# Five-phase stack of attention, wide attention, time mixing and MLP layers

A Trainium2 kernel in raw Bass, and a series of changes to it. Each change is traced through the code, then its result is given.

The kernel takes 16 batches of 256 tokens through five phases, each reading one DRAM activation and writing the next. Within a phase `pipeline` runs stages such as `front`, `scan` and `tail` on successive batches in one turn; the first and last turns are peeled and the rest stand in a `Fori` of two turns a trip. Five instruction queues work side by side: PE multiplies and transposes into eight PSUM banks, DVE, ACTE and POOL compute, and DMAs are issued from queues such as SP and POOL. Order between queues comes from semaphores: `did` and `moved` add counts under a lane and step name, and `need` turns such a name, with a batch lag, into a wait. `ring` does the same for buffers that are used in rotation.

## The inputs

The reference program's inputs, by name, type and shape:

~~~text
x: float32 [16, 256, 512]
ctx_2048: float32 [16, 256, 512]
mask_BxS2_bf1: bool [16, 256]
L0_xattn_Wq: float32 [512, 512]
L0_xattn_Wk: float32 [512, 512]
L0_xattn_Wv: float32 [512, 512]
L0_xattn_Wo: float32 [512, 512]
L0_xattn_ln_gamma: float32 [512]
L0_xattn_ln_beta: float32 [512]
L0_xattn_gate: float32 [1]
L1_xattn_w_q: float32 [512, 512]
L1_xattn_w_k: float32 [512, 512]
L1_xattn_w_v: float32 [512, 512]
L1_xattn_w_o: float32 [512, 512]
L1_xattn_alpha: float32 []
L2_xattn_ln1_w: float32 [512]
L2_xattn_ln1_b: float32 [512]
L2_xattn_ln2_w: float32 [512]
L2_xattn_ln2_b: float32 [512]
L2_xattn_maa_x: float32 [512]
L2_xattn_maa_w1: float32 [512, 160]
L2_xattn_maa_w2: float32 [5, 32, 512]
L2_xattn_maa_stack: float32 [1, 5, 512]
L2_xattn_time_decay: float32 [512]
L2_xattn_td_w1: float32 [512, 64]
L2_xattn_td_w2: float32 [64, 512]
L2_xattn_u: float32 [32, 16, 1]
L2_xattn_Wr: float32 [512, 512]
L2_xattn_Wk: float32 [512, 512]
L2_xattn_Wv: float32 [512, 512]
L2_xattn_Wg: float32 [512, 512]
L2_xattn_Wo: float32 [512, 512]
L2_xattn_gn_w: float32 [512]
L2_xattn_gn_b: float32 [512]
L2_xattn_ffn_maa_k: float32 [512]
L2_xattn_ffn_maa_r: float32 [512]
L2_xattn_Wfk: float32 [512, 512]
L2_xattn_Wfr: float32 [512, 512]
L2_xattn_Wfv: float32 [512, 512]
L3_xattn_ln1_w: float32 [512]
L3_xattn_ln1_b: float32 [512]
L3_xattn_q_w: float32 [512, 512]
L3_xattn_q_b: float32 [512]
L3_xattn_k_w: float32 [512, 512]
L3_xattn_k_b: float32 [512]
L3_xattn_v_w: float32 [512, 512]
L3_xattn_v_b: float32 [512]
L3_xattn_cproj_w: float32 [512, 512]
L3_xattn_cproj_b: float32 [512]
L3_xattn_ln2_w: float32 [512]
L3_xattn_ln2_b: float32 [512]
L3_xattn_fc_w: float32 [512, 2048]
L3_xattn_fc_b: float32 [2048]
L3_xattn_proj_w: float32 [2048, 512]
L3_xattn_proj_b: float32 [512]
~~~

## The kernel

This version passes the check below. Parts that the changes do not touch are left out, as marked.

~~~python
from contextlib import ExitStack
import numpy as np
import concourse.bass as bass
from concourse import mybir
F32 = mybir.dt.float32
F32R = mybir.dt.float32r
U8 = mybir.dt.uint8
ALU = mybir.AluOpType
ACT = mybir.ActivationFunctionType
AX = mybir.AxisListType
P = 128
B = 16
T = 256
NT = T // P
D = 512
KC = D // P
H = 16
HD = D // H
RH = 32
RS = D // RH
GH = P // RS
DM = 32
NMIX = 5
DD = 64
INNER = 4 * D
NI = INNER // P
EPS = 1e-5
FMAX = 3.4028235e38
JH = 4
class Batch:
    def __init__(self, u, c):
        self.u, self.c = u, c
        self.par = c % 2
    def times(self, n, plus=0):
        return self.u * (2 * n) + (self.c * n + plus)
    def half(self, n, plus=0):
        return self.u * n + ((self.c // 2) * n + plus)
    def back(self, lag):
        return Batch(self.u, self.c - lag)
    def exists(self):
        return not isinstance(self.u, int) or 0 <= 2 * self.u + self.c
class Steps:
    def __init__(self, nc, ctx, seen):
        self.nc, self.ctx, self.seen, self.found, self.sems, self.waited = nc, ctx, seen, {}, {}, {}
        self.base, self.free = {}, []
        self.names = {id(nc.tensor): "pe", id(nc.vector): "dve", id(nc.scalar): "act",
                      id(nc.gpsimd): "pool", id(nc.sync): "sp"}
    def sem(self, *key):
        if key not in self.sems:
            reuse = self.free and key[0] != "held" and not self.software(key)
            self.sems[key], self.base[key] = (self.free.pop(0) if reuse else
                                              (self.ctx.enter_context(self.nc.semaphore("_".join(map(str, key)))), 0))
        return self.sems[key]
    def software(self, key):
        return key[1] == "dma" and key[2] in ("st", "stackQ", "stackK")
# ... lines 56 to 63 left out
class Lane:
    def __init__(self, steps, name, b):
        self.s, self.name, self.b, self.par, self.n = steps, name, b, b.par, {}
    def did(self, eng, ins, *names):
        key = (self.name, self.s.names[id(eng)])
        self.n[key] = self.n.get(key, 0) + 1
        ins.then_inc(self.s.sem(*key), 1)
        for step in names:
            self.s.found[(self.name, step)] = (key, self.n[key])
    def moved(self, ins, step):
        key = (self.name, "dma", step)
        self.n[key] = self.n.get(key, 0) + 16
        ins.then_inc(self.s.sem(*key, self.par), 16)
        self.s.found[(self.name, step)] = (key, None)
# ... lines 78 to 82 left out
    def end(self):
        for key, n in self.n.items():
            self.s.found[key] = n
    def need(self, eng, *steps, lag=0, of=None):
        lane = of or self.name
        for step in steps:
            b = Batch(0, 0) if lane.endswith("setup") else self.b.back(lag)
            if not b.exists():
                continue
            assert b.c >= 0
            key, count = self.s.seen.get((lane, step), ((lane, "pe"), 1))
            per = self.s.seen.get(key, 1)
            full = key if count is not None else (*key, b.par)
            sem = self.s.sem(*full)
            base = self.s.base[full]
            if count is None:
                value, const = b.half(per, base + per), base + (b.c // 2) * per + per
            else:
                value, const = b.times(per, base + count), base + b.c * per + count
            known = (id(eng), sem.name if hasattr(sem, "name") else id(sem))
            if self.s.waited.get(known, -10 ** 9) >= const:
                continue
            self.s.waited[known] = const
            eng.wait_ge(sem, value)
            if eng in (self.s.nc.sync, self.s.nc.gpsimd):
                self.hold(eng)
    def hold(self, eng):
        eng.sem_inc(self.s.sem("held", self.s.names[id(eng)]), 1)
    def ring(self, eng, step, n, depth, total):
        if n >= depth:
            self.need(eng, f"{step}{n - depth}")
        else:
            self.need(eng, f"{step}{n - depth + total}", lag=1)
def pipeline(nc, steps, lanes, stages):
    K = len(stages)
    peel = K + (B - K) % 2
    def turn(u, c):
        steps.waited = {}
        work = []
        for k, stage in enumerate(stages):
            b = Batch(u, c - k)
            if isinstance(u, int) and not 0 <= c - k < B:
                continue
            lane = Lane(steps, lanes[k], b)
            work.append([stage(lane), lane, 0, max(steps.seen.get((lanes[k], "yields"), 1), 1)])
        while work:
            w = min(work, key=lambda w: w[2] / w[3])
            try:
                next(w[0])
                w[2] += 1
            except StopIteration:
                steps.found[(w[1].name, "yields")] = w[2]
                w[1].end()
                work.remove(w)
    for t in range(peel):
        turn(0, t)
    with nc.Fori(0, (B - peel) // 2) as u:
        turn(u, peel)
        turn(u, peel + 1)
    for t in range(B, B + K - 1):
        turn(0, t)
def program(nc, d, seen):
    PE, DVE, ACTE, POOL, SP = nc.tensor, nc.vector, nc.scalar, nc.gpsimd, nc.sync
    top = ExitStack()
    steps = Steps(nc, top, seen)
    with top:
        def tile(ctx, name, shape, dt=F32):
            return ctx.enter_context(nc.sbuf_tensor(name, shape, dt))
        def pair(ctx, name, shape):
            return [tile(ctx, f"{name}_{part}", shape, F32R) for part in ("hi", "lo")]
        def both(ctx, make, name, *a):
            return [make(ctx, f"{name}{i}", *a) for i in range(2)]
        banks = [top.enter_context(nc.psum_tensor(f"bank{i}", [P, 512], F32)) for i in range(8)]
        ident = tile(top, "ident", [P, P])
        headsum = tile(top, "headsum", [P, GH])
        mhalf = tile(top, "mhalf", [P, RH * NT])
        def setup_done(S, *engines):
            S.end()
            for e in engines:
                for step in [k[1] for k in steps.found if k[0] == S.name and isinstance(steps.found[k], tuple)]:
                    S.need(e, step, of=S.name)
        S = Lane(steps, "const_setup", Batch(0, 0))
        S.did(POOL, POOL.memset(ident[:, :], 0.0), "zero")
        S.need(POOL, "zero", of="const_setup")
        S.did(POOL, POOL.affine_select(out=ident[:, :], in_=ident[:, :], compare_op=ALU.not_equal, fill=1.0,
                                       base=0, pattern=[[-1, P]], channel_multiplier=1), "ident")
        S.did(POOL, POOL.memset(mhalf[:, :], -0.5), "mhalf")
        S.did(POOL, POOL.memset(headsum[:, :], 1.0), "ones")
        S.need(POOL, "ones", of="const_setup")
# ... lines 172 to 184 left out
        def parts(pr, *idx):
            return [t[idx] for t in pr]
        def load_weights(ctx, S, names, scales={}):
            out = []
            tmp = ExitStack()
            stage = [tmp.enter_context(nc.sbuf_tensor(f"{S.name}_stage{i}", [P, KC * D], F32, side="right"))
                     for i in range(2)]
            for i, (name, src) in enumerate(names):
                rows, cols = src.shape
                c = rows // min(rows, P)
                w = pair(ctx, f"w_{name}", [min(rows, P), c, cols])
                st = stage[i % 2][0:min(rows, P), 0:c * cols].rearrange("p (c n) -> p c n", c=c)
                if i >= 2:
                    S.need(SP, f"lo{i - 2}", of=S.name)
                S.slot(SP.dma_start(st, src.rearrange("(c p) n -> p c n", p=min(rows, P))), f"load{i}", f"stage{i % 2}")
                S.need(ACTE, f"load{i}", of=S.name)
                f = scales.get(name, 1.0)
                S.did(ACTE, ACTE.activation(w[0][:, :, :], st, ACT.Copy, scale=f), f"hi{i}")
                S.need(DVE, f"hi{i}", f"load{i}", of=S.name)
                S.did(DVE, DVE.scalar_tensor_tensor(w[1][:, :, :], st, f, w[0][:, :, :].bitcast(F32), ALU.mult, ALU.subtract), f"lo{i}")
                out.append(w)
            tmp.close()
            return out
        def columns(ctx, S, name, key=None):
            src = d[name]
            n = src.shape[0] // P
            t = tile(ctx, f"c_{name}", [P, n])
            with nc.allow_non_contiguous_dma(reason="a vector of features, once"):
                S.moved(SP.dma_start(t[:, :], src.rearrange("(c p) -> p c", p=P)), "vectors")
            return t
        def rows(ctx, S, name):
            n = d[name].shape[0]
            t = tile(ctx, f"r_{name}", [P, n])
            S.moved(SP.dma_start(t[:, :], d[name].rearrange("(a n) -> a n", a=1).broadcast_to([P, n])), "vectors")
            return t
        def norm_steps(L, x, xn, st, src):
            stats, agg, rstd = st
            L.need(DVE, src)
            L.need(DVE, "pow", "norm1", lag=1)
# ... lines 224 to 241 left out
        def norm_tiles(ctx, name):
            return (tile(ctx, f"{name}_stats", [P, NT, 6]), tile(ctx, f"{name}_agg", [P, NT, 2]),
                    tile(ctx, f"{name}_rstd", [P, NT]))
        def xpose(L, x, bank, c2, name):
            for c in range(2):
                for t in range(NT):
                    ins = PE.transpose(bank[:, c * T + t * P:c * T + (t + 1) * P],
                                       x[:, t, (2 * c2 + c) * P:(2 * c2 + c + 1) * P], ident[:, :])
            L.did(PE, ins, name)
        def split(L, full, pr, name, free=None):
            if free:
                L.need(ACTE, free, lag=1)
            L.did(ACTE, ACTE.activation(pr[0][:], full, ACT.Copy), f"{name}_hi")
            L.need(POOL, f"{name}_hi")
            L.did(POOL, POOL.tensor_tensor(pr[1][:], full, pr[0][:].bitcast(F32), ALU.subtract), f"{name}_lo")
# ... lines 257 to 261 left out
        def chunk2(t, c2):
            return t[:, 2 * c2:2 * c2 + 2, :]
        def as2(bank, n=T):
            return bank[:, 0:2 * n].rearrange("p (c t) -> p c t", c=2)
        def proj_T(bank, w, xT, c2):
            for c in range(2):
                m = 2 * c2 + c
# ... lines 269 to 271 left out
            return ins
        def proj_N(bank, w, xT, t, k0=0, kn=KC, **kw):
            return product(bank[:, :],
                           [(parts(xT, slice(None), k, slice(t * P, (t + 1) * P)), parts(w, slice(None), k, slice(None)))
                            for k in range(k0, k0 + kn)], **kw)
        def tokens(ap, b):
            return ap[bass.ds(b.times(T), T), :].rearrange("(t p) f -> p t f", p=P)
        def attention(ph, x_in, x_out, first):
            ctx = ExitStack()
            with ctx:
                S = Lane(steps, f"{ph}setup", Batch(0, 0))
                PREPARE, FRONT, HEADS, OUT = [f"{ph}{i}" for i in range(4)]
# ... lines 284 to 311 left out
                V = both(ctx, tile, f"{ph}_V", [P, NT, D])
                m8 = both(ctx, tile, f"{ph}_m8", [P, T], U8)
                mb = both(ctx, tile, f"{ph}_mb", [P, T])
                NS = 4
# ... lines 316 to 324 left out
                NF = 8
# ... lines 326 to 340 left out
                def front(L):
# ... lines 342 to 356 left out
                    use, later = [0], []
                    def bank():
                        n = use[0]
                        use[0] += 1
                        L.ring(PE, "ev", n, 2, NF)
                        return n, fb[n % 2]
# ... lines 363 to 421 left out
                    def values(src, xT):
                        for t in range(NT):
                            n, bk = bank()
                            L.need(PE, f"{src}_lo")
                            for half in range(2):
                                ins = proj_N(bk, wv, xT, t, 2 * half, 2, first=half == 0, last=half == 1)
                                if half == 0:
                                    yield
                            L.did(PE, ins, f"mmV{t}")
                            L.need(DVE, f"mmV{t}")
                            L.need(DVE, f"av{H - 1}", lag=2, of=HEADS)
                            if first:
                                L.did(DVE, DVE.tensor_copy(V[par][:, t, :], bk[:, :]), f"ev{n}", "V")
                            else:
                                L.did(DVE, DVE.tensor_tensor(V[par][:, t, :], bk[:, :], vb[:, :], ALU.add), f"ev{n}", "V")
                            yield
                    Q = lambda *a: features("Q", wq, *a, QKp, (0, 0, 1), None if first else qb)
                    K = lambda *a: features("K", wk, *a, QKp, (0, 1, 0), None if first else kb)
# ... lines 440 to 454 left out
                def heads(L):
                    q, k, v = Qs[L.par], Ks[L.par], V[L.par]
                    def scores(h):
                        L.need(PE, "stackQ", "stackK", of=FRONT)
                        L.ring(PE, "smin", h, 2, H)
                        for t in range(NT):
                            ins = PE.matmul(sb[h % 2][:, t * T:(t + 1) * T], q[:, h, t * P:(t + 1) * P], k[:, h, :],
                                            start=True, stop=True)
                        L.did(PE, ins, f"qk{h}")
                    def softmax(h):
                        L.need(DVE, f"qk{h}")
                        L.need(DVE, "mask1", of=FRONT)
                        L.ring(DVE, "tr", h, NS, H)
                        if h == 0:
                            L.need(DVE, f"exp{H - 1}_1", lag=1)
                        L.hold(DVE)
                        for t in range(NT):
                            L.did(DVE, DVE.tensor_tensor_reduce(
                                out=sm[h % NS][:, t, :], in0=sb[h % 2][:, t * T:(t + 1) * T], in1=mb[L.par][:, :], scale=1.0,
                                scalar=FMAX, op0=ALU.add, op1=ALU.min, accum_out=smin[:, t, h:h + 1]), f"min{h}_{t}", f"smin{h}")
                        if h == 0:
                            L.need(ACTE, "rsum", lag=1)
                        for t in range(NT):
                            L.need(ACTE, f"min{h}_{t}")
                            L.did(ACTE, ACTE.activation(sm[h % NS][:, t, :], sm[h % NS][:, t, :], ACT.Exp, scale=-1.0,
                                                        bias=smin[:, t, h:h + 1], accum_out=ssum[:, t, h:h + 1]), f"exp{h}_{t}")
                    def transpose_p(h):
                        L.need(PE, f"exp{h}_1")
                        L.ring(PE, "pT", h, 1, H)
                        for kt in range(NT):
                            for t in range(NT):
                                ins = PE.transpose(tb[:, kt * T + t * P:kt * T + (t + 1) * P],
                                                   sm[h % NS][:, t, kt * P:(kt + 1) * P], ident[:, :])
                        L.did(PE, ins, f"tr{h}")
                        e = ACTE if h % PT_ACT == 1 else DVE
                        L.need(e, f"tr{h}")
                        L.ring(e, "av", h, NPT, H)
                        if e is ACTE:
                            L.did(e, ACTE.activation(pT[h % NPT][:, :, :], as2(tb), ACT.Copy), f"pT{h}")
                        else:
                            L.did(e, DVE.tensor_copy(pT[h % NPT][:, :, :], as2(tb)), f"pT{h}")
                    def values(h):
                        L.need(PE, "V", of=FRONT)
                        L.need(PE, f"pT{h}")
                        if h == 0:
                            L.need(PE, "on1", lag=1)
                        for t in range(NT):
                            for kt in range(NT):
                                ins = PE.matmul(ob[t][:, h * HD:(h + 1) * HD], pT[h % NPT][:, kt, t * P:(t + 1) * P],
                                                v[:, kt, h * HD:(h + 1) * HD], start=kt == 0, stop=kt == NT - 1)
                        L.did(PE, ins, f"av{h}")
                    for _ in range(HEAD_PAD):
                        yield
                    for h in range(H + SKEW + AVS):
                        if h < H:
                            scores(h)
                            softmax(h)
                        yield
                        if 0 <= h - SKEW - AVS < H:
                            values(h - SKEW - AVS)
                        if 0 <= h - SKEW < H:
                            transpose_p(h - SKEW)
                        yield
                    L.need(DVE, f"exp{H - 1}_1")
                    L.need(DVE, "on1", lag=1)
                    L.did(DVE, DVE.reciprocal(rsum[:, :, :], ssum[:, :, :]), "rsum")
                    L.need(DVE, "rsum", f"av{H - 1}")
                    L.need(DVE, "ox1", lag=1, of=OUT)
                    for t in range(NT):
                        L.did(DVE, DVE.tensor_tensor(on[:, t, :].rearrange("p (h e) -> p h e", h=H),
                                                     ob[t][:, :].rearrange("p (h e) -> p h e", h=H),
                                                     rsum[:, t, :, None].broadcast_to([P, H, HD]), ALU.mult), f"on{t}")
                    for _ in range(HEAD_TAIL):
                        yield
                def out(L):
                    L.need(SP, "st", lag=1)
                    L.moved(SP.dma_start(xo[:, :, :], tokens(x_in, L.b)), "ld_xo")
                    yield
                    yield
# ... lines 534 to 572 left out
        def finish(ph, lanes):
            for name in lanes:
                for b in (B - 2, B - 1):
                    L = Lane(steps, name, Batch(0, b))
# ... lines 577 to 580 left out
        def wide_attention(x_in, x_out):
            ctx = ExitStack()
            with ctx:
                S = Lane(steps, "Bsetup", Batch(0, 0))
                G = pair(ctx, "G", [P, KC, D])
                U = pair(ctx, "U", [P, KC, D])
# ... lines 587 to 618 left out
                fb = banks[0:4]
                def evac(L, bank, pr_c, n, free):
                    L.need(ACTE, f"mm{n}")
                    for f, lag, of in free:
# ... lines 623 to 722 left out
        def time_mix(x_in, z_out):
            ctx = ExitStack()
            with ctx:
                S = Lane(steps, "Csetup", Batch(0, 0))
# ... lines 727 to 729 left out
                def plain(name, src):
                    rows_, cols = src.shape
                    p = min(rows_, P)
                    t_ = tile(ctx, f"w_{name}", [p, rows_ // p, cols])
                    S.moved(SP.dma_start(t_[:, :, :], src.rearrange("(c p) n -> p c n", p=p)), "weights")
                    return t_
                w1 = plain("maa_w1", d["L2_xattn_maa_w1"])
                w2a = plain("maa_w2a", d["L2_xattn_maa_w2"][0:P, :])
                w2b = plain("maa_w2b", d["L2_xattn_maa_w2"][P:NMIX * DM, :])
                wv, td1, td2 = plain("Wv", d["L2_WvT"]), plain("td_w1", d["L2_xattn_td_w1"]), plain("td_w2", d["L2_xattn_td_w2"])
                wk, wr, wg = plain("Wk", d["L2_WkT"]), plain("Wr", d["L2_WrT"]), plain("Wg", d["L2_WgT"])
                S.need(DVE, "vectors", of=S.name)
                for t_, n in ((gn_w, "half_w"), (gn_b, "half_b")):
                    S.did(DVE, DVE.tensor_scalar(t_[:, :], t_[:, :], 0.5, None, ALU.mult), n)
                setup_done(S, PE, DVE, ACTE, POOL, SP)
                x = both(ctx, tile, "C_x", [P, NT, D])
                nst = norm_tiles(ctx, "C")
                xn = tile(ctx, "C_xn", [P, NT, D])
                xaT = both(ctx, tile, "C_xaT", [P, KC, T + 1])
                sx = tile(ctx, "C_sx", [P, KC, T])
                xi = tile(ctx, "C_xi", [P, KC, T])
                mf = both(ctx, tile, "C_mix", [P, KC, T])
                tx = tile(ctx, "C_tx", [P, 2, T])
                tdt = tile(ctx, "C_tdt", [DD, T])
                th = both(ctx, tile, "C_th", [P, 2, T])
                vT = tile(ctx, "C_vT", [P, KC, T])
                ruk = tile(ctx, "C_ruk", [P, KC, T])
                vtok = both(ctx, tile, "C_vtok", [P, NT, D])
                wT = both(ctx, tile, "C_wT", [P, KC, T])
                kT = both(ctx, tile, "C_kT", [P, KC, T])
                rT = both(ctx, tile, "C_rT", [P, KC, T])
                gT = both(ctx, tile, "C_gT", [P, KC, T])
                ctok = both(ctx, tile, "C_ctok", [P, NT, RH])
                s0 = both(ctx, tile, "C_s0", [P, KC, RS])
                NV, NX = 4, 4
                Vb = [tile(ctx, f"C_V{i}", [P, JH, T]) for i in range(NV)]
                Sx = [tile(ctx, f"C_S{i}", [P, JH, T]) for i in range(NX)]
                og = tile(ctx, "C_og", [P, NT * RH, RS])
                sq = tile(ctx, "C_sq", [P, NT * RH, RS])
                s1 = tile(ctx, "C_s1", [P, NT * RH])
                s2 = tile(ctx, "C_s2", [P, NT * RH])
                zT = tile(ctx, "C_zT", [P, KC, T])
                fb, NF = banks[0:4], 28
                YB, ZB = banks[4:6], banks[6:8]
                QN = RS // JH
                UN = KC * QN
                FRONT, SCAN, TAIL = "C0", "C1", "C2"
                def plain_T(bank, w, xT, c2):
                    for c in range(2):
                        m = 2 * c2 + c
                        for k in range(KC):
                            ins = PE.matmul(bank[:, c * T:(c + 1) * T], w[:, k, m * P:(m + 1) * P], xT[:, k, :],
                                            start=k == 0, stop=k == KC - 1)
                    return ins
                def front(L):
                    b, par = L.b, L.par
                    n = [0]
                    xa = xaT[par]
                    def bank():
                        k = n[0]
                        n[0] += 1
                        L.ring(PE, "ev", k, 4, NF)
                        return k, fb[k % 4]
                    L.need(SP, "norm1", lag=2)
                    L.moved(SP.dma_start(x[par][:, :, :], tokens(x_in, b)), "ld_x")
                    L.need(SP, "add4", lag=2)
                    load_column0(L, xa, 1, "ld_prev")
# ... lines 797 to 840 left out
                    def weights(i):
                        f = order[i]
                        w2, r = (w2a if f < 4 else w2b), slice(DM * (f % 4), DM * (f % 4) + DM)
                        held[i] = []
                        for c2 in range(2):
                            k, bk = bank()
                            held[i].append((k, bk))
                            L.need(PE, "tx")
                            for c in range(2):
                                m = 2 * c2 + c
                                ins = PE.matmul(bk[:, c * T:(c + 1) * T], w2[r, 0, m * P:(m + 1) * P], tx[r, f // 4, :],
                                                start=True, stop=True)
                            L.did(PE, ins, f"w2mm{f}_{c2}", f"w2mm{f}")
                    def mixed(i):
                        f = order[i]
                        for c2, (k, bk) in enumerate(held[i]):
                            L.need(DVE, f"w2mm{f}_{c2}")
                            L.need(DVE, f"proj{order[i - 2]}", lag=0 if i >= 2 else 1)
                            for c in range(2):
                                m = 2 * c2 + c
                                L.did(DVE, DVE.scalar_tensor_tensor(mf[i % 2][:, m, :], bk[:, c * T:(c + 1) * T],
                                                                    stack[:, KC * f + m:KC * f + m + 1], sx[:, m, :],
                                                                    ALU.add, ALU.mult), f"ev{k}", f"mixed{f}")
                    def add(i):
                        f = order[i]
                        L.need(POOL, f"mixed{f}")
                        L.did(POOL, POOL.tensor_tensor(mf[i % 2][:, :, :], mf[i % 2][:, :, :], xa[:, :, 1:T + 1], ALU.add), f"add{f}")
                    def project(i, w):
                        f = order[i]
                        held[f"p{f}"] = []
                        for c2 in range(2):
                            k, bk = bank()
                            held[f"p{f}"].append((k, bk))
                            L.need(PE, f"add{f}")
                            L.did(PE, plain_T(bk, w, mf[i % 2], c2), f"proj{f}_{c2}", f"proj{f}")
                    def copy_out(f, dst, name):
                        for c2, (k, bk) in enumerate(held[f"p{f}"]):
                            L.need(ACTE, f"proj{f}_{c2}")
                            L.did(ACTE, ACTE.activation(chunk2(dst, c2), as2(bk), ACT.Copy), f"ev{k}", name)
                    def v_out():
                        L.need(ACTE, "st_v", "vx", lag=1)
                        copy_out(2, vT, "v")
                        L.need(SP, "v")
                        L.moved(SP.dma_start(d["vT"][bass.ds(b.times(D), D), :].rearrange("(c p) t -> p c t", p=P),
                                             vT[:, :, :]), "st_v")
                    def v_tokens():
                        held["vt"] = []
                        for t in range(NT):
                            k, bk = bank()
                            held["vt"].append((k, bk))
                            L.need(PE, "v")
                            for c in range(KC):
                                ins = PE.transpose(bk[:, c * P:(c + 1) * P], vT[:, c, t * P:(t + 1) * P], ident[:, :])
                            L.did(PE, ins, f"vx{t}", "vx")
                    def v_tokens_out():
                        for t, (k, bk) in enumerate(held["vt"]):
                            L.need(ACTE, f"vx{t}")
                            L.need(ACTE, "cv", lag=2, of=SCAN)
                            L.did(ACTE, ACTE.activation(vtok[par][:, t, :], bk[:, :], ACT.Copy), f"ev{k}", "vtok")
                    def decay_down():
                        k, bk = bank()
                        held["td1"] = (k, bk)
                        L.need(PE, "add1")
                        for q in range(KC):
# ... lines 905 to 931 left out
                    def k_out():
                        L.need(ACTE, f"a{UN - 1}", lag=2, of=SCAN)
                        copy_out(0, kT[par], "k")
                    def r_out():
                        L.need(ACTE, f"m{UN - 1}", f"m{UN - 2}", lag=2, of=SCAN)
                        copy_out(3, rT[par], "r")
                    def coefficient():
                        L.need(DVE, "k", "r")
                        L.need(DVE, "cmm", lag=1)
# ... lines 941 to 952 left out
                    def coefficient_out():
                        k, bk = held["c"]
                        L.need(ACTE, "cmm")
                        L.need(ACTE, "cv", lag=2, of=SCAN)
                        L.did(ACTE, ACTE.activation(ctok[par][:, :, :].rearrange("p t h -> p (t h)"), bk[:, 0:NT * RH], ACT.Copy),
                              f"ev{k}", "c")
                    def gate_tanh():
                        for c2, (k, bk) in enumerate(held["p4"]):
                            L.need(ACTE, f"proj4_{c2}")
                            L.need(ACTE, f"g{c2}", lag=1)
                            L.did(ACTE, ACTE.activation(th[c2][:, :, :], as2(bk), ACT.Tanh, scale=0.5), f"th{c2}")
                    def gate():
                        for c2, (k, bk) in enumerate(held["p4"]):
                            L.need(DVE, f"th{c2}")
                            L.need(DVE, "z", lag=2, of=TAIL)
                            L.did(DVE, DVE.scalar_tensor_tensor(chunk2(gT[par], c2), th[c2][:, :, :], 1.0, as2(bk), ALU.add, ALU.mult),
                                  f"ev{k}", f"g{c2}", "g")
                    plan = [
                        [lambda: weights(0)],
                        [lambda: mixed(0)],
                        [lambda: add(0), lambda: weights(1)],
                        [lambda: mixed(1)],
                        [lambda: add(1), lambda: project(0, wv)],
                        [v_out, decay_down],
                        [decay_tanh, lambda: weights(2), v_tokens],
                        [lambda: mixed(2), v_tokens_out, decay_up],
                        [lambda: add(2), decay_out, lambda: weights(3)],
                        [lambda: mixed(3)],
                        [lambda: add(3), lambda: project(2, wk)],
                        [k_out],
                        [lambda: weights(4)],
                        [lambda: mixed(4), lambda: project(3, wr)],
                        [r_out, lambda: add(4)],
                        [coefficient, lambda: project(4, wg)],
                        [gate_tanh, coefficient_sum],
                        [gate, coefficient_out],
                    ]
                    for slot in plan:
                        for act in slot:
                            act()
# ... lines 993 to 995 left out
                def scan(L):
                    b, par = L.b, L.par
                    w, k, r, s = wT[par], kT[par], rT[par], s0[par]
                    def load(n):
                        g, q = n // QN, n % QN
                        L.need(SP, "st_v", of=FRONT)
                        L.ring(SP, "red", n, NV, UN)
                        src = d["vT"][bass.ds(b.times(D, g * P), P), :].rearrange("(h j) t -> h j t", j=RS)[:, q * JH:(q + 1) * JH, :]
                        L.slot(SP.dma_start(Vb[n % NV][:, :, :].rearrange("p j t -> p (j t)"),
                                            src.rearrange("h j t -> h (j t)")[:, None, :].broadcast_to([GH, RS, JH * T])),
                               f"ld_v{n}", f"v_slot{n % NV}")
                    def reduce(n):
                        g, q = n // QN, n % QN
                        L.need(PE, f"m{n}")
                        if n == 0:
                            L.need(PE, "og1", lag=1)
                        for t in range(NT):
                            for j in range(JH):
                                out = YB[t][:, g * P:(g + 1) * P].rearrange("p (h j) -> p h j", j=RS)[:, :, q * JH + j]
                                ins = PE.matmul(out, Vb[n % NV][:, j, t * P:(t + 1) * P], headsum[:, :], start=True, stop=True)
                        L.did(PE, ins, f"red{n}")
                    def product_kv(n):
                        g, q = n // QN, n % QN
                        v, sc = Vb[n % NV], Sx[n % NX]
                        L.need(DVE, f"ld_v{n}")
                        L.need(DVE, "w", "k", of=FRONT)
                        L.did(DVE, DVE.tensor_tensor(v[:, :, :], v[:, :, :], k[:, g:g + 1, :].broadcast_to([P, JH, T]), ALU.mult), f"a{n}")
                        L.need(ACTE, "ld_s0", of=FRONT)
                        L.ring(ACTE, "m", n, NX, UN)
                        L.did(ACTE, ACTE.activation(sc[:, :, 0:1], s[:, g, q * JH:(q + 1) * JH, None], ACT.Copy), f"s0_{n}")
                    load(0)
                    load(1)
                    product_kv(0)
                    for n in range(UN):
                        if n + 2 < UN:
                            load(n + 2)
                        g, q = n // QN, n % QN
                        v, sc = Vb[n % NV], Sx[n % NX]
                        if n + 1 < UN:
                            product_kv(n + 1)
                        L.need(DVE, "ld_s0", of=FRONT)
                        L.need(DVE, f"a{n}")
                        L.ring(DVE, "m", n, NX, UN)
                        for j in range(JH):
                            L.did(DVE, DVE.tensor_tensor_scan(sc[:, j, 1:T], w[:, g, 0:T - 1], v[:, j, 0:T - 1],
                                                              s[:, g, q * JH + j:q * JH + j + 1], ALU.mult, ALU.add), f"scan{n}")
                        e = POOL if q in POOL_UNITS else DVE
                        L.need(e, f"scan{n}", f"s0_{n}")
                        L.need(e, "r", of=FRONT)
# ... lines 1045 to 1048 left out
                    L.need(POOL, "c", "vtok", of=FRONT)
                    L.need(POOL, "zx1", lag=1, of=TAIL)
                    L.did(POOL, POOL.tensor_tensor(og[:, :, :], vtok[par][:, :, :].rearrange("p t (h j) -> p (t h) j", j=RS),
                                                   ctok[par][:, :, :].rearrange("p t h -> p (t h)")[:, :, None]
                                                   .broadcast_to([P, NT * RH, RS]), ALU.mult), "cv")
                    reduce(UN - 1)
                    yield
                    L.need(DVE, "cv", f"red{UN - 1}")
                    for t in range(NT):
                        o = og[:, t * RH:(t + 1) * RH, :]
                        L.did(DVE, DVE.tensor_tensor(o, YB[t][:, :].rearrange("p (h j) -> p h j", j=RS), o, ALU.add), f"og{t}")
                def tail(L):
                    b, par = L.b, L.par
                    L.need(DVE, "og1", of=SCAN)
                    L.need(DVE, "centred", lag=1)
                    L.did(DVE, DVE.reduce_sum(s1[:, :], og[:, :, :], AX.X), "sum")
                    L.need(DVE, "sum")
                    L.did(DVE, DVE.tensor_scalar(s1[:, :], s1[:, :], 1.0 / RS, None, ALU.mult), "mean")
                    yield
                    L.need(POOL, "mean")
                    L.did(POOL, POOL.tensor_tensor(og[:, :, :], og[:, :, :], s1[:, :, None].broadcast_to([P, NT * RH, RS]),
                                                   ALU.subtract), "centred")
                    yield
                    L.need(ACTE, "centred")
                    L.need(ACTE, "sumsq", lag=1)
                    L.did(ACTE, ACTE.activation(sq[:, :, :], og[:, :, :], ACT.Square), "sq")
                    yield
                    L.need(DVE, "sq")
                    L.need(DVE, "normed", lag=1)
                    L.did(DVE, DVE.reduce_sum(s2[:, :], sq[:, :, :], AX.X), "sumsq")
                    L.need(DVE, "sumsq")
                    L.did(DVE, DVE.tensor_scalar(s2[:, :], s2[:, :], 1.0 / RS, EPS, ALU.mult, ALU.add), "var")
                    yield
                    L.need(ACTE, "var")
                    L.did(ACTE, ACTE.activation(s2[:, :], s2[:, :], ACT.Sqrt), "std")
                    yield
                    L.need(DVE, "std")
                    L.did(DVE, DVE.reciprocal(s2[:, :], s2[:, :]), "rstd")
                    yield
                    L.need(POOL, "rstd")
                    L.did(POOL, POOL.tensor_tensor(og[:, :, :], og[:, :, :], s2[:, :, None].broadcast_to([P, NT * RH, RS]),
                                                   ALU.mult), "normed")
                    yield
                    flat = og[:, :, :].rearrange("p (t h) j -> p t (h j)", t=NT)
                    for c2 in range(2):
                        L.need(PE, "normed")
                        L.need(PE, f"zev{c2}", lag=1)
                        xpose(L, flat, ZB[c2], c2, f"zx{c2}")
                    yield
                    for c2 in range(2):
                        L.need(ACTE, f"zx{c2}")
                        L.need(ACTE, "st", lag=1)
                        for c in range(2):
                            m = 2 * c2 + c
                            L.did(ACTE, ACTE.activation(zT[:, m, :], ZB[c2][:, c * T:(c + 1) * T], ACT.Identity,
                                                        scale=gn_w[:, m:m + 1], bias=gn_b[:, m:m + 1]), f"zev{c2}")
                    yield
                    L.need(POOL, "zev1")
                    L.need(POOL, "g", of=FRONT)
                    L.did(POOL, POOL.tensor_tensor(zT[:, :, :], zT[:, :, :], gT[par][:, :, :], ALU.mult), "z")
                    yield
                    L.need(SP, "z")
                    L.moved(SP.dma_start(z_out[bass.ds(b.times(D), D), :].rearrange("(c p) t -> p c t", p=P), zT[:, :, :]), "st")
                    for _ in range(4):
                        yield
                pipeline(nc, steps, [FRONT, SCAN, TAIL], [front, scan, tail])
                finish("C", [TAIL])
        def channel_mix(x_in, z_in, x_out):
            ctx = ExitStack()
            with ctx:
                S = Lane(steps, "Dsetup", Batch(0, 0))
                ln_w, ln_b, fk, fr = [columns(ctx, S, "L2_xattn_" + n) for n in ("ln2_w", "ln2_b", "ffn_maa_k", "ffn_maa_r")]
                wo, wfk, wfr, wfv = load_weights(ctx, S, [(n, d[f"L2_{n}T"]) for n in ("Wo", "Wfk", "Wfr", "Wfv")])
                setup_done(S, PE, DVE, ACTE, POOL, SP)
                zT = tile(ctx, "D_zT", [P, KC, T])
                zTp = pair(ctx, "D_zTp", [P, KC, T])
                x = tile(ctx, "D_x", [P, NT, D])
                x1 = both(ctx, tile, "D_x1", [P, NT, D])
                xr = both(ctx, tile, "D_xr", [P, NT, D])
                nst = norm_tiles(ctx, "D")
                xn = tile(ctx, "D_xn", [P, NT, D])
# ... lines 1130 to 1229 left out
        def mlp(x_in, x_out):
            ctx = ExitStack()
            with ctx:
                S = Lane(steps, "Fsetup", Batch(0, 0))
# ... lines 1234 to 1244 left out
                NH = 4
# ... lines 1246 to 1248 left out
                NU = NI // 2
# ... lines 1250 to 1272 left out
                def back(L):
# ... lines 1274 to 1313 left out
                    for t in range(NT):
                        L.need(DVE, f"pj{NU - 1}")
                        L.need(DVE, "x_pb", of="F0")
                        L.need(DVE, "st", lag=1)
                        L.did(DVE, DVE.tensor_tensor(y[:, t, :], banks[6 + t][:, :], x[par][:, t, :], ALU.add), f"out{t}")
                    L.need(POOL, "out1")
                    L.moved(POOL.dma_start(tokens(x_out, L.b), y[:, :, :]), "st")
                    yield
                pipeline(nc, steps, ["F0", "F1"], [front, back])
                finish("F", ["F1"])
        at = [d["x"], d["x1"], d["x2"], d["x3"], d["x4"]]
        flow = {"A": lambda i, o: attention("A", i, o, True), "B": wide_attention,
                "CD": lambda i, o: (time_mix(i, d["zT"]), channel_mix(i, d["zT"], o)),
                "E": lambda i, o: attention("E", i, o, False), "F": mlp}
        todo = [k for k in flow if k in PHASES]
        for n, k in enumerate(todo):
            flow[k](at[n], d["out"] if n == len(todo) - 1 else at[n + 1])
    return steps.found
PHASES = ["A", "B", "CD", "E", "F"]
POOL_UNITS = (1, 3)
SKEW = 2
HEAD_PAD = 8
FRONT_PAD = 1
HEAD_TAIL = 4
AVS = 2
NPT = 3
STACK = 3
OUT_PAD = 30
PREP = 7
PT_ACT = 2
_NAMES = ["L0_xattn_ln_gamma", "L0_xattn_ln_beta", "L0_xattn_gate", "L1_xattn_w_q", "L1_xattn_w_k", "L1_xattn_w_v",
          "L1_xattn_alpha", "L3_xattn_ln1_w", "L3_xattn_ln1_b", "L3_xattn_q_w", "L3_xattn_q_b", "L3_xattn_k_w",
          "L3_xattn_k_b", "L3_xattn_v_w", "L3_xattn_v_b", "L3_xattn_cproj_w", "L3_xattn_cproj_b",
          "L3_xattn_ln2_w", "L3_xattn_ln2_b", "L3_xattn_fc_w", "L3_xattn_fc_b", "L3_xattn_proj_w", "L3_xattn_proj_b"] \
# ... lines 1348 to 1363 left out
def build(nc, arrays, seen):
    d = {n: nc.dram_tensor(f"in_{n}", v.shape, mybir.dt.from_np(v.dtype), kind="ExternalInput").ap()
         for n, v in arrays.items()}
    d["out"] = nc.dram_tensor("out_0", (B * T, D), F32, kind="ExternalOutput").ap()
    for n in ("x1", "x2", "x3", "x4"):
        d[n] = nc.dram_tensor(f"act_{n}", (B * T, D), F32, kind="Internal").ap()
    d["zT"] = nc.dram_tensor("act_zT", (B * D, T), F32, kind="Internal").ap()
    d["vT"] = nc.dram_tensor("act_vT", (B * D, T), F32, kind="Internal").ap()
# ... lines 1372 to 1382 left out
~~~

## The check

Each version is built for the chip and then run in the instruction-level simulator with its race detector on. The run must end, and the outputs must be finite and agree with the reference within bounds. A version can fail by a data race (a PSUM bank conflict among them), a semaphore race, a deadlock, NaN or inf, wrong values, a read of memory that it has not written, or a refusal by the build. The simulator fills memory that was never written with NaN and refuses most reads of bytes that still belong to an earlier tile.

## Change 1, to the kernel above

~~~diff
--- before.py
+++ after.py
@@ -1107,8 +1107,8 @@
                     L.need(POOL, "g", of=FRONT)
                     L.did(POOL, POOL.tensor_tensor(zT[:, :, :], zT[:, :, :], gT[par][:, :, :], ALU.mult), "z")
                     yield
-                    L.need(SP, "z")
-                    L.moved(SP.dma_start(z_out[bass.ds(b.times(D), D), :].rearrange("(c p) t -> p c t", p=P), zT[:, :, :]), "st")
+                    L.need(POOL, "z")
+                    L.moved(POOL.dma_start(z_out[bass.ds(b.times(D), D), :].rearrange("(c p) t -> p c t", p=P), zT[:, :, :]), "st")
                     for _ in range(4):
                         yield
                 pipeline(nc, steps, [FRONT, SCAN, TAIL], [front, scan, tail])
~~~

The change issues the store of `zT` to `z_out` in the tail of `time_mix` from the POOL queue instead of the SP queue, and moves the wait on "z" to POOL with it. Two things are to be checked: whether the "st" semaphores serve only DMAs that may share a semaphore with this store, and whether "zev0" and "zev1" overwrite `zT` only after the previous batch's store has read it.

`moved` builds the key ("C2", "dma", "st") and asks `sem` for it with the batch's parity. `software` is true for a DMA step named "st", so `sem` takes nothing from `free` and opens a new semaphore with base 0. In lane C2 this store is the only step of that name: 16 batches on two semaphores, eight each, all from POOL. The Trainium skill, page "DMA: Bandwidth & Descriptors", lets all 16 engines post one increment for a DMA issued from GpSimd. No SP transfer of this lane adds to these counts, and 16 per batch is right.

"z" is the third POOL step of the lane, after "centred" and "normed". POOL waits for a count that its own queue has already issued, so the wait is met and the store reads finished data.

Ahead of "zev0", `L.need(ACTE, "st", lag=1)` asks for 16 * ((b - 1) // 2 + 1) on the other parity's semaphore, the full count of batch b - 1's store. "zev1" stands behind the same wait and "z" behind "zev1", so `zT` changes only after that store has finished.

Verdict: it passes the check.

Result: the version passed the check.

## Change 2, on top of change 1

~~~diff
--- before.py
+++ after.py
@@ -506,14 +506,14 @@
                     for _ in range(HEAD_PAD):
                         yield
                     for h in range(H + SKEW + AVS):
+                        if 0 <= h - SKEW < H:
+                            transpose_p(h - SKEW)
                         if h < H:
                             scores(h)
                             softmax(h)
                         yield
                         if 0 <= h - SKEW - AVS < H:
                             values(h - SKEW - AVS)
-                        if 0 <= h - SKEW < H:
-                            transpose_p(h - SKEW)
                         yield
                     L.need(DVE, f"exp{H - 1}_1")
                     L.need(DVE, "on1", lag=1)
@@ -761,7 +761,7 @@
                 gT = both(ctx, tile, "C_gT", [P, KC, T])
                 ctok = both(ctx, tile, "C_ctok", [P, NT, RH])
                 s0 = both(ctx, tile, "C_s0", [P, KC, RS])
-                NV, NX = 4, 4
+                NV, NX = C_NV, C_NX
                 Vb = [tile(ctx, f"C_V{i}", [P, JH, T]) for i in range(NV)]
                 Sx = [tile(ctx, f"C_S{i}", [P, JH, T]) for i in range(NX)]
                 og = tile(ctx, "C_og", [P, NT * RH, RS])
@@ -865,14 +865,12 @@
                         f = order[i]
                         L.need(POOL, f"mixed{f}")
                         L.did(POOL, POOL.tensor_tensor(mf[i % 2][:, :, :], mf[i % 2][:, :, :], xa[:, :, 1:T + 1], ALU.add), f"add{f}")
-                    def project(i, w):
+                    def project(i, w, c2):
                         f = order[i]
-                        held[f"p{f}"] = []
-                        for c2 in range(2):
-                            k, bk = bank()
-                            held[f"p{f}"].append((k, bk))
-                            L.need(PE, f"add{f}")
-                            L.did(PE, plain_T(bk, w, mf[i % 2], c2), f"proj{f}_{c2}", f"proj{f}")
+                        k, bk = bank()
+                        held.setdefault(f"p{f}", []).append((k, bk))
+                        L.need(PE, f"add{f}")
+                        L.did(PE, plain_T(bk, w, mf[i % 2], c2), f"proj{f}_{c2}", f"proj{f}")
                     def copy_out(f, dst, name):
                         for c2, (k, bk) in enumerate(held[f"p{f}"]):
                             L.need(ACTE, f"proj{f}_{c2}")
@@ -880,9 +878,10 @@
                     def v_out():
                         L.need(ACTE, "st_v", "vx", lag=1)
                         copy_out(2, vT, "v")
-                        L.need(SP, "v")
-                        L.moved(SP.dma_start(d["vT"][bass.ds(b.times(D), D), :].rearrange("(c p) t -> p c t", p=P),
-                                             vT[:, :, :]), "st_v")
+                        L.need(ACTE, "v")
+                        L.hold(ACTE)
+                        L.moved(ACTE.dma_start(d["vT"][bass.ds(b.times(D), D), :].rearrange("(c p) t -> p c t", p=P),
+                                               vT[:, :, :]), "st_v")
                     def v_tokens():
                         held["vt"] = []
                         for t in range(NT):
@@ -972,18 +971,22 @@
                         [lambda: mixed(0)],
                         [lambda: add(0), lambda: weights(1)],
                         [lambda: mixed(1)],
-                        [lambda: add(1), lambda: project(0, wv)],
+                        [lambda: add(1), lambda: project(0, wv, 0)],
+                        [lambda: project(0, wv, 1)],
                         [v_out, decay_down],
                         [decay_tanh, lambda: weights(2), v_tokens],
                         [lambda: mixed(2), v_tokens_out, decay_up],
                         [lambda: add(2), decay_out, lambda: weights(3)],
                         [lambda: mixed(3)],
-                        [lambda: add(3), lambda: project(2, wk)],
+                        [lambda: add(3), lambda: project(2, wk, 0)],
+                        [lambda: project(2, wk, 1)],
                         [k_out],
                         [lambda: weights(4)],
-                        [lambda: mixed(4), lambda: project(3, wr)],
+                        [lambda: mixed(4), lambda: project(3, wr, 0)],
+                        [lambda: project(3, wr, 1)],
                         [r_out, lambda: add(4)],
-                        [coefficient, lambda: project(4, wg)],
+                        [coefficient, lambda: project(4, wg, 0)],
+                        [lambda: project(4, wg, 1)],
                         [gate_tanh, coefficient_sum],
                         [gate, coefficient_out],
                     ]
@@ -1023,12 +1026,12 @@
                         L.need(ACTE, "ld_s0", of=FRONT)
                         L.ring(ACTE, "m", n, NX, UN)
                         L.did(ACTE, ACTE.activation(sc[:, :, 0:1], s[:, g, q * JH:(q + 1) * JH, None], ACT.Copy), f"s0_{n}")
-                    load(0)
-                    load(1)
+                    for n in range(C_AHEAD):
+                        load(n)
                     product_kv(0)
                     for n in range(UN):
-                        if n + 2 < UN:
-                            load(n + 2)
+                        if n + C_AHEAD < UN:
+                            load(n + C_AHEAD)
                         g, q = n // QN, n % QN
                         v, sc = Vb[n % NV], Sx[n % NX]
                         if n + 1 < UN:
@@ -1329,16 +1332,19 @@
         for n, k in enumerate(todo):
             flow[k](at[n], d["out"] if n == len(todo) - 1 else at[n + 1])
     return steps.found
-PHASES = ["A", "B", "CD", "E", "F"]
+PHASES = "CD".split("_")
 POOL_UNITS = (1, 3)
 SKEW = 2
 HEAD_PAD = 8
-FRONT_PAD = 1
+FRONT_PAD = 2
 HEAD_TAIL = 4
-AVS = 2
+AVS = 1
+C_NV = 6
+C_NX = 3
+C_AHEAD = 4
 NPT = 3
 STACK = 3
-OUT_PAD = 30
+OUT_PAD = 24
 PREP = 7
 PT_ACT = 2
 _NAMES = ["L0_xattn_ln_gamma", "L0_xattn_ln_beta", "L0_xattn_gate", "L1_xattn_w_q", "L1_xattn_w_k", "L1_xattn_w_v",
~~~

The change reorders `transpose_p`, halves the steps of `project`, stores `vT` from ACTE, and sets new constants, among them `C_NV`, `C_NX`, `C_AHEAD` and `PHASES`. Two things are to be checked: whether each `ring` wait on "red" and "m" covers the last use of the same `Vb` or `Sx` buffer, across batches too, and whether the phases in `PHASES` leave in `d["out"]` what the reference holds.

`UN` is KC * QN = 4 * 4 = 16 and `NV` becomes 6, so `Vb[1]`, for one, serves units 1, 7 and 13 of a batch, and "red13" reads it last. For `n < depth`, `ring` asks for `f"{step}{n - depth + total}"` of the previous batch, so `load(1)` waits for "red11". `load(0)` before it asks only for "red10", and "st_v" guards `d["vT"]`. Because 16 is no multiple of 6, the wait is two units short for n = 0 to 3. The DMA of `load(1)` rewrites `Vb[1]` with no printed wait ordering it after the PE reads of "red13", a fault on a chip too.

`Sx` has the same gap: with `NX` = 3, unit 15 uses `Sx[0]` last, yet n = 0 asks for "m13". That write is in `product_kv(0)`, which `scan` issues after the loads.

`PHASES` now holds only "CD", so `d["out"]` receives `time_mix` and `channel_mix` of `d["x"]`, without the four other phases of the version it starts from. Outputs are compared only after the run, so the race on `Vb` comes first.

Verdict: it fails with a data race.

Result: the version failed with a data race.

~~~text
RaceCondition: Single-core race (core 0)
WRITE(C_V1) without proper synchronization with prior op READ(C_V1) which is PE instruction #329, but this WRITE is only synchronized with PE instructions through #328. The current op is SDMA packets on HWDGE queue of SP (qSPDynamicHW) engines 0,1,2,3,4,5,6,7 (#52 on engine 0).
Prior Instruction I-1004 :  PE Matmult wait:S[C1_pool]>=7 out=[dt.float32@bank4_set+388:[[512, 128], [16, 8]]] in=[dt.float32@headsum_set:[[8, 128], [1, 8]], dt.float32@C_V1_set:[[1024, 128], [1, 128]]] start_tensor_calc=True stop_tensor_calc=True tile_size=(128, 128) tile_position=(0, 0) 
[cut]
~~~

## Change 3, to the kernel above

~~~diff
--- before.py
+++ after.py
@@ -1052,14 +1052,13 @@
                                                    ctok[par][:, :, :].rearrange("p t h -> p (t h)")[:, :, None]
                                                    .broadcast_to([P, NT * RH, RS]), ALU.mult), "cv")
                     reduce(UN - 1)
-                    yield
-                    L.need(DVE, "cv", f"red{UN - 1}")
+                def tail(L):
+                    b, par = L.b, L.par
+                    L.need(DVE, "cv", f"red{UN - 1}", of=SCAN)
                     for t in range(NT):
                         o = og[:, t * RH:(t + 1) * RH, :]
                         L.did(DVE, DVE.tensor_tensor(o, YB[t][:, :].rearrange("p (h j) -> p h j", j=RS), o, ALU.add), f"og{t}")
-                def tail(L):
-                    b, par = L.b, L.par
-                    L.need(DVE, "og1", of=SCAN)
+                    L.need(DVE, "og1")
                     L.need(DVE, "centred", lag=1)
                     L.did(DVE, DVE.reduce_sum(s1[:, :], og[:, :, :], AX.X), "sum")
                     L.need(DVE, "sum")
~~~

The change moves the two adds of `YB` into `og`, steps "og0" and "og1", from the end of `scan` to the start of `tail`, and drops the yield before them. Two things are to be checked: whether `reduce(0)` writes `YB` only after the previous batch's "og1" has read it, and whether "cv" writes `og` only after the previous batch's "zx1" has read it.

`reduce(0)` guards its matmuls with `L.need(PE, "og1", lag=1)`. There is no `of`, so `need` looks up ("C1", "og1"). The adds now call `did` on the lane of `tail`, which records ("C2", "og1"). The lookup takes its default, `((lane, "pe"), 1)`: the first of lane C1's 16 "red" counts in the batch before, which is PE's own "red0".

`pipeline` runs `scan` of batch b and `tail` of batch b - 1 in one turn. "red0" of batch b can therefore write `YB`, banks 4 and 5, while "og0" of batch b - 1 on DVE still reads bank 4. The Trainium skill, page "PSUM — Partial Sum Buffer", forbids two engines on one bank and quadrant at once, and `start=True` would also overwrite sums not yet read.

"cv" waits on `L.need(POOL, "zx1", lag=1, of=TAIL)`, which names its lane and is still recorded there. "zx1" follows "normed", which follows "og1" through the waits of `tail`, so `og` is safe. The first unordered pair is on bank 4.

Verdict: it fails with a data race.

Result: the version failed with a data race.

~~~text
PsumBankConflict: PSUM bank conflict (core 0): PE WRITE(bank4) and the earlier DVE READ(bank4) both use PSUM bank 4, partitions 0-31, and nothing orders them: the earlier instruction is DVE instruction #1948 and engine PE is only synchronized with DVE instructions through #1947. Two engines may not access one 2048-byte PSUM bank within the same 32-partition quadrant at the same time, reads included and whether or not their bytes overlap (here partitions 0-127 on DVE and 0-127 on PE): the bank is one single-ported RAM per partition and the hardware does not arbitrate. On trn2 the NEFF runs to completion and NRT reports TRAINIUM_NC_ERROR_TYPE_PSUM_COLLISION (NRT_EXEC_COMPLETED_WITH_ERR, code 1004), a colliding read can return corrupted data and a colliding Activation or DVE write is mostly dropped; measured for every pairing of a PE write, an Activation read or write and a DVE read or write in one block, clean across quadrants and across banks. Order the two with a semaphore wait, or put them on different banks. (neuron-cc's scheduler fences such pairs, in a pass concourse does not run; Tile serializes the accesses to each PSUM bank.)
[cut]
~~~
